# A change to a kernel

A Trainium2 kernel in Tile for eight cores. Each change is traced through the code before it is run; then its result is given, and at the end why.

## The inputs

From the reference program:

~~~python
kernel_name = 'mk_decoder_preln_d1_seqx_r4_e17f54'
~~~

The reference program's inputs, by name, type and shape, before any split over the cores:

~~~text
x: bfloat16 [4, 512, 512]
ctx_2048: bfloat16 [4, 512, 512]
L0_attn_wq: bfloat16 [512, 2048]
L0_attn_wk: bfloat16 [512, 512]
L0_attn_wv: bfloat16 [512, 512]
L0_attn_wo: bfloat16 [2048, 512]
L0_ffn_Wg: bfloat16 [512, 8]
L0_ffn_W1: bfloat16 [8, 512, 704]
L0_ffn_W3: bfloat16 [8, 512, 704]
L0_ffn_W2: bfloat16 [8, 704, 512]
L0_ffn_sw1: bfloat16 [512, 704]
L0_ffn_sw3: bfloat16 [512, 704]
L0_ffn_sw2: bfloat16 [704, 512]
~~~

## The kernel

This version passes the check below.

~~~python
import numpy as np
import ml_dtypes
import concourse.bass as bass
from concourse import mybir
from concourse.masks import make_identity
from concourse.replica_groups import get_cc_xor_peer_info
from concourse.libnrt import logical_to_physical_core_id, get_dma_mask_from_physical, CoreAddress
F32 = mybir.dt.float32
BF = mybir.dt.bfloat16
I32 = mybir.dt.int32
U32 = mybir.dt.uint32
AF = mybir.ActivationFunctionType
ALU = mybir.AluOpType
AX = mybir.AxisListType
POOL = mybir.EngineType.Pool
SPLIT = 2.0 ** 20
SUBN = 1.5 * 2.0 ** 14
GRP = [list(range(8))]
PAIR = [[0, 1], [2, 3], [4, 5], [6, 7]]
MT = [128, 128, 128, 128, 96, 96]
MO = [0, 128, 256, 384, 512, 608]
def input_shard_spec():
    b = ("core_a", "core_b")
    a = ("core_a", "core_b", "hbm")
    return {
        "x": (b, None, None),
        "ctx_2048": (b, None, None),
        "L0_attn_wq": (None, "hbm"),
        "L0_attn_wk": (None, "hbm"),
        "L0_attn_wv": (None, "hbm"),
        "L0_attn_wo": ("hbm", None),
        "L0_ffn_W1": (a, None, None),
        "L0_ffn_W3": (a, None, None),
        "L0_ffn_W2": (a, None, None),
    }
def _rope_table():
    pos = np.arange(512, dtype=np.float32)
    fr = (10000.0 ** (-np.arange(0, 64, 2, dtype=np.float32) / 64)).astype(np.float32)
    th = np.outer(fr, pos).astype(np.float32)
    cs = np.stack([np.cos(th), np.sin(th)], 1)
    return np.tile(cs, (4, 1, 1)).astype(ml_dtypes.bfloat16)
class _InOrder:
    def __init__(self, tc, eng):
        self.tc, self.eng, self.on = tc, eng, False
    def __getattr__(self, name):
        fn = getattr(self.eng, name)
        def call(*a, **k):
            ins = fn(*a, **k)
            return self.tc.keep_in_program_order(ins) if self.on else ins
        return call
def kernel(tc, ins, outs):
    nc = tc.nc
    G, SP = nc.gpsimd, nc.sync
    T, S, V = _InOrder(tc, nc.tensor), _InOrder(tc, nc.scalar), _InOrder(tc, nc.vector)
    pid = nc.partition_id(engines=[mybir.EngineType.DVE])
    par = pid % 2
    with (
        tc.sbuf_pool(name="cst", bufs=1) as cst,
        tc.sbuf_pool(name="big", bufs=1) as big,
        tc.sbuf_pool(name="wrk", bufs=2) as wrk,
        tc.sbuf_pool(name="sml", bufs=4) as sml,
        tc.psum_pool(name="psA", bufs=2) as psA,
        tc.psum_pool(name="psB", bufs=2) as psB,
        tc.psum_pool(name="psC", bufs=2) as psC,
        tc.tile_pool(name="drm", bufs=1, space=bass.MemoryType.DRAM) as drm,
    ):
        xt = big.tile([128, 4, 512], BF, name="xt")
        xsrc = ins["x"][0].rearrange("(n p) d -> p n d", p=128)
        for t in range(4):
            SP.dma_start(out=xt[:, t], in_=xsrc[:, t])
        wk = big.tile([128, 4, 256], BF, name="wk")
        SP.dma_start(out=wk[:], in_=ins["L0_attn_wk"].rearrange("(n p) d -> p n d", p=128))
        cs = cst.tile([128, 2, 512], BF, name="cs")
        SP.dma_start(out=cs[:], in_=nc.inline_tensor(_rope_table(), name="ropetab")[:])
        wq = big.tile([128, 4, 1024], BF, name="wq", tag="wqsel")
        wqs = ins["L0_attn_wq"].rearrange("(n p) d -> p n d", p=128)
        for t in range(4):
            SP.dma_start(out=wq[:, t], in_=wqs[:, t])
        wv = big.tile([128, 4, 256], BF, name="wv")
        SP.dma_start(out=wv[:], in_=ins["L0_attn_wv"].rearrange("(n p) d -> p n d", p=128))
        cx = big.tile([128, 4, 512], BF, name="cx")
        SP.dma_start(out=cx[:], in_=ins["ctx_2048"][0].rearrange("(n p) d -> p n d", p=128))
        wo = big.tile([128, 8, 512], BF, name="wo")
        SP.dma_start(out=wo[:], in_=ins["L0_attn_wo"].rearrange("(n p) d -> p n d", p=128))
        wg = cst.tile([128, 4, 16], BF, name="wg")
        SP.dma_start(out=wg[:, :, 0:8], in_=ins["L0_ffn_Wg"].rearrange("(n p) d -> p n d", p=128))
        def load_ffn(nm, a1, a3, a2):
            w1 = big.tile([128, 4, 704], BF, name=nm + "1")
            SP.dma_start(out=w1[:], in_=a1.rearrange("(n p) d -> p n d", p=128))
            w3 = big.tile([128, 4, 704], BF, name=nm + "3")
            SP.dma_start(out=w3[:], in_=a3.rearrange("(n p) d -> p n d", p=128))
            w2 = big.tile([128, 6, 512], BF, name=nm + "2")
            SP.dma_start(out=w2[:, 0:4], in_=a2[0:512].rearrange("(n p) d -> p n d", p=128))
            SP.dma_start(out=w2[0:96, 4:6], in_=a2[512:704].rearrange("(n p) d -> p n d", p=96))
            return w1, w3, w2
        sw = load_ffn("sw", ins["L0_ffn_sw1"], ins["L0_ffn_sw3"], ins["L0_ffn_sw2"])
        ew = load_ffn("ew", ins["L0_ffn_W1"][0], ins["L0_ffn_W3"][0], ins["L0_ffn_W2"][0])
        ones = cst.tile([128, 512], BF, name="ones")
        V.memset(ones[:], 1.0)
        wrm = psC.tile([128, 512], F32, name="mm")
        for _ in range(17):
            T.matmul(wrm[:], lhsT=ones[:, 0:128], rhs=ones[:], start=True, stop=True)
        ident = cst.tile([128, 128], BF, name="ident")
        make_identity(nc, ident[:])
        vx = big.tile([128, 4, 4, 65], BF, name="vx")
        def rsqrt(y, var, n, eps=1e-5):
            vh = sml.tile([128, n], F32, name="vh%d" % n)
            V.tensor_scalar(vh[:], var, eps, 0.5, ALU.add, ALU.mult)
            V.tensor_scalar(y.bitcast(I32), vh[:].bitcast(I32), -0.5, float(0x5F3759DF - (1 << 22)), ALU.mult, ALU.add)
            for _ in range(2):
                t = sml.tile([128, n], F32, name="nt%d" % n)
                if n == 1:
                    V.scalar_tensor_tensor(t[:], y, vh[:], y, ALU.mult, ALU.mult)
                else:
                    V.tensor_tensor(t[:], y, y, ALU.mult)
                    V.tensor_tensor(t[:], t[:], vh[:], ALU.mult)
                V.scalar_tensor_tensor(y, t[:], 1.5, y, ALU.subtract, ALU.mult)
            return vh
        def ln_stats(src):
            st = sml.tile([128, 6], F32, name="st")
            V.bn_stats(st[:], src)
            mv = sml.tile([128, 2], F32, name="mv")
            V.bn_aggr(mv[:], st[:])
            return mv
        def transpose4(src, dst, both=True):
            tp = psC.tile([128, 4, 128], BF, name="mm")
            for k in range(4):
                T.transpose(tp[:, k], src[:, k * 128:(k + 1) * 128], ident[:])
            if both == "act":
                S.copy(dst, tp[:])
            elif both:
                S.copy(dst[:, 0:2], tp[:, 0:2])
                V.tensor_copy(dst[:, 2:4], tp[:, 2:4])
            else:
                V.tensor_copy(dst, tp[:])
        def e4m3_round(q, d, a, b):
            V.scalar_tensor_tensor(d[:, a:b], q[:, a:b], SPLIT, q[:, a:b], ALU.mult, ALU.subtract)
            V.scalar_tensor_tensor(q[:, a:b], q[:, a:b], SPLIT, d[:, a:b], ALU.mult, ALU.subtract)
            V.tensor_scalar(q[:, a:b], q[:, a:b], SUBN, SUBN, ALU.add, ALU.subtract)
        xnT = big.tile([128, 4, 512], BF, name="xnT", tag="xnh")
        mv4 = cst.tile([128, 4, 2], F32, name="mv4")
        for t in range(4):
            st = sml.tile([128, 6], F32, name="st")
            V.bn_stats(st[:], xt[:, t])
            V.bn_aggr(mv4[:, t], st[:])
        eps = cst.tile([128, 1], F32, name="eps")
        G.memset(eps[:], 1e-5)
        rs4 = cst.tile([128, 4], F32, name="rs4")
        S.activation(rs4[:], mv4[:, :, 1], AF.Sqrt, bias=eps[:])
        V.reciprocal(rs4[:], rs4[:])
        for t in range(4):
            xn = wrk.tile([128, 512], BF, name="xn", bufs=4)
            V.tensor_scalar(xn[:], xt[:, t], mv4[:, t, 0:1], rs4[:, t:t + 1], ALU.subtract, ALU.mult)
            tp = (psC, psB)[t // 2].tile([128, 4, 128], BF, name=("mm", "pv")[t // 2])
            for k in range(4):
                T.transpose(tp[:, k], xn[:, k * 128:(k + 1) * 128], ident[:])
            (S.copy, V.tensor_copy)[t // 2](xnT[:, :, t * 128:(t + 1) * 128], tp[:])
        def proj_rope(lhs, outA, outB):
            ps = psA.tile([128, 2, 512], F32, name="big")
            for hf in range(2):
                for k in range(4):
                    T.matmul(ps[:, hf], lhsT=lhs(k, hf), rhs=xnT[:, k], start=(k == 0), stop=(k == 3))
            ab = wrk.tile([128, 2, 512], BF, name="ab")
            S.copy(ab[:], ps[:])
            c = wrk.tile([128, 2, 512], BF, name="rc")
            s = wrk.tile([128, 2, 512], BF, name="rsn")
            V.tensor_mul(c[:], ab[:], cs[:, 0:1].to_broadcast([128, 2, 512]))
            V.tensor_mul(s[:], ab[:], cs[:, 1:2].to_broadcast([128, 2, 512]))
            V.tensor_sub(outA, c[:, 0], s[:, 1])
            V.tensor_add(outB, c[:, 1], s[:, 0])
        kAB = big.tile([128, 2, 512], BF, name="kAB", tag="kx")
        wkp = big.tile([128, 4, 2, 128], BF, name="wkp")
        wk5 = wk[:].rearrange("p k (g h d) -> p k g h d", g=4, h=2)
        for h in range(2):
            G.tensor_copy(wkp[:, :, h].rearrange("p k (g d) -> p k g d", g=4), wk5[:, :, :, h])
        identf = cst.tile([128, 128], F32, name="identf")
        iot8 = cst.tile([128, 8], F32, name="iot8")
        G.iota(iot8[:], pattern=[[1, 8]], base=0, channel_multiplier=0, allow_small_or_imprecise_dtypes=True)
        own1 = cst.tile([128, 1], F32, name="own1")
        V.tensor_copy(own1[:], iot8[:, bass.ds(par, 1)])
        own0 = cst.tile([128, 1], F32, name="own0")
        V.tensor_scalar(own0[:], own1[:], -1.0, 1.0, ALU.mult, ALU.add)
        V.tensor_copy(identf[:], ident[:])
        V.memset(wg[:, :, 8:9], 1.0 / 512.0)
        ca = cst.tile([128, 16], F32, name="ca")
        V.tensor_reduce(ca[:], cx[:].rearrange("p n (b k) -> p (n b) k", b=4), axis=AX.X, op=ALU.max,
                        apply_absolute_value=True)
        proj_rope(lambda k, hf: wkp[:, k, hf], kAB[:, 0], kAB[:, 1])
        qAB = big.tile([128, 2, 4, 512], BF, name="qAB", tag="qx")
        wqp = big.tile([128, 4, 8, 128], BF, name="wqp", tag="wqx")
        for k in range(4):
            (V.tensor_copy if k == 3 else G.tensor_copy)(
                wqp[:, k].rearrange("p c (g d) -> p c g d", g=4), wq[:, k].rearrange("p (g c d) -> p c g d", g=4, c=8))
        def q_mm(half, jp, ps, parts):
            for jj, hf in parts:
                for k in range(4):
                    T.matmul(ps[:, jj, hf], lhsT=wqp[:, k, 4 * jp + 2 * jj + hf], rhs=xnT[:, k, 256 * half:256 * half + 256],
                             start=(k == 0), stop=(k == 3))
        def q_rope(half, jp, ps):
            tk = slice(256 * half, 256 * half + 256)
            ab = wrk.tile([128, 2, 2, 256], BF, name="ab")
            S.copy(ab[:], ps[:])
            c = wrk.tile([128, 2, 2, 256], BF, name="rc")
            s = wrk.tile([128, 2, 2, 256], BF, name="rsn")
            for z, dst in ((0, c), (1, s)):
                V.tensor_mul(dst[:].rearrange("p j h t -> p (j h) t"), ab[:].rearrange("p j h t -> p (j h) t"),
                             cs[:, z, tk].unsqueeze(1).to_broadcast([128, 4, 256]))
            V.tensor_sub(qAB[:, 0, 2 * jp:2 * jp + 2, tk], c[:, :, 0], s[:, :, 1])
            V.tensor_add(qAB[:, 1, 2 * jp:2 * jp + 2, tk], c[:, :, 1], s[:, :, 0])
        HALVES = ((0, 0), (0, 1), (1, 0), (1, 1))
        T.on = S.on = V.on = True
        for half, jp in ((0, 0), (0, 1), (1, 0)):
            qp = psA.tile([128, 2, 2, 256], F32, name="big")
            q_mm(half, jp, qp, HALVES)
            q_rope(half, jp, qp)
        G.memset(vx[:, :, :, 64:65], 1.0)
        def v_proj(t):
            if True:
                ps = psC.tile([128, 256], F32, name="mm")
                for k in range(4):
                    T.matmul(ps[:], lhsT=xnT[:, k, t * 128:(t + 1) * 128], rhs=wv[:, k], start=(k == 0), stop=(k == 3))
                S.copy(vx[:, t, :, 0:64], ps[:].rearrange("p (g d) -> p g d", g=4))
        pts, ob, oTs = {}, {}, {}
        QI = {1: 0, 3: 1, 0: 2, 2: 3}
        rcs = cst.tile([128, 4, 16], F32, name="rcs")
        KBS = {qb: [qb] + list(range(qb)) for qb in range(4)}
        def scores(qb, kb, gp, warm=0):
            if gp == 0:
                pts[qb, kb] = wrk.tile([128, 4, 4, 128], BF, name="pt", bufs=8)
            sp = psA.tile([128, 2, 512], F32, name="big")
            for _ in range(warm):
                T.matmul(sp[:, 0], lhsT=ones[:, 0:128], rhs=ones[:], start=True, stop=True)
            for hf in range(2):
                for g in (2 * gp, 2 * gp + 1):
                    r = slice(32 * g, 32 * g + 32)
                    T.matmul(sp[:, g % 2], lhsT=kAB[r, hf, kb * 128:(kb + 1) * 128],
                             rhs=qAB[r, hf, :, qb * 128:(qb + 1) * 128], start=(hf == 0), stop=(hf == 1),
                             tile_position=(32 * g, 0))
            sl = pts[qb, kb][:, 2 * gp:2 * gp + 2]
            S.activation(sl.rearrange("p a j q -> p (a j q)"), sp[:].rearrange("p a q -> p (a q)"), AF.Exp, scale=0.125)
            if kb == qb:
                s8 = sl.rearrange("p a j q -> p (a j) q")
                with tc.high_priority():
                    G.affine_select(out=s8, in_=s8, compare_op=ALU.is_ge, fill=0.0, base=0,
                                    pattern=[[0, 8], [1, 128]], channel_multiplier=-1)
        def attn_pv(qb, *gs):
            if 0 in gs:
                ob[qb] = wrk.tile([128, 16, 64], BF, name="o", bufs=2)
            for g in gs:
                pv = psB.tile([128, 4, 65], F32, name="pv")
                for j in range(4):
                    for kb in KBS[qb]:
                        T.matmul(pv[:, j], lhsT=pts[qb, kb][:, g, j], rhs=vx[:, kb, g], start=(kb == qb), stop=(kb == KBS[qb][-1]))
                rc = rcs[:, QI[qb], 4 * g:4 * g + 4]
                V.reciprocal(rc, pv[:, :, 64])
                V.tensor_tensor(ob[qb][:, 4 * g:4 * g + 4], pv[:, :, 0:64], rc.unsqueeze(2).to_broadcast([128, 4, 64]), ALU.mult)
        def attn_tr(qb, *hs, both=False):
            if 0 in hs:
                oTs[qb] = wrk.tile([128, 8, 128], BF, name="oT")
            o2 = ob[qb][:].rearrange("p h d -> p (h d)")
            for h in hs:
                transpose4(o2[:, 512 * h:512 * h + 512], oTs[qb][:, 4 * h:4 * h + 4], both=both)
        wps = {}
        def attn_wo(qb, *cs_, add=True):
            if 0 in cs_:
                wps[qb] = psC.tile([128, 512], F32, name="mm")
            for c in cs_:
                T.matmul(wps[qb][:], lhsT=oTs[qb][:, c], rhs=wo[:, c], start=(c == 0), stop=(c == 7))
            if 7 in cs_:
                attn_fin({3: 0, 1: 0, 2: 1, 0: 1}[qb], {3: 0, 2: 0, 1: 1, 0: 1}[qb], wps[qb], add)
        part = [big.tile([128, 2, 512], BF, name=f"part{i}") for i in range(2)]
        acc = [big.tile([128, 512], F32, name=f"acc{i}") for i in range(2)]
        def attn_fin(i, slot, ps, add=True):
            S.copy(part[i][:, slot], ps[:])
            if add:
                attn_acc(i, slot, ps)
        def attn_acc(i, slot, ps):
            own = (own1, own0)[slot]
            if slot == 1:
                xo = xt[:].rearrange("p a d -> p (a d)")[:, bass.ds((par * 2 + (1 - i)) * 512, 512)]
                V.scalar_tensor_tensor(acc[i][:], ps[:], own[:], xo, ALU.mult, ALU.add)
            else:
                V.scalar_tensor_tensor(acc[i][:], ps[:], own[:], acc[i][:], ALU.mult, ALU.add)
        recvs = [big.tile([128, 512], BF, name=f"recv{i}") for i in range(2)]
        def exchange(i):
            recv = recvs[i]
            with tc.collective(replica_groups=GRP, shared_outs=[recv[:]], sems=1, alternate_barrier_sems=True) as cc:
                (r,) = cc.sems
                for arm in tc.SwitchCoreId([POOL], n=512):
                    p = get_cc_xor_peer_info(arm.logical, 1, node_id_4=arm.node_id_4)
                    cc.remote_dma(recv[:], part[i][:, arm.logical % 2], remote_sem=r, pid=p.peer_pid,
                                  routing_id=p.peer_routing_id, dma_engine_mask=p.peer_dma_mask)
                cc.wait_inc(r, 16, acquire=[recv[:]])
        x2 = big.tile([128, 2, 512], F32, name="x2")
        x3 = [big.tile([128, 512], BF, name=f"x3_{i}") for i in range(2)]
        x3T = big.tile([128, 4, 256], BF, name="x3T")
        rs3 = cst.tile([128, 2], F32, name="rs3")
        l8 = cst.tile([128, 2, 8], F32, name="l8")
        m8 = cst.tile([128, 2, 8], F32, name="m8")
        oh = cst.tile([128, 2, 8], BF, name="oh")
        xall = [big.tile([128, 8, 512], BF, name=f"xall{i}", tag=("wqx", "qx")[i]) for i in range(2)]
        ohall = cst.tile([128, 8, 16], BF, name="ohall")
        hS = big.tile([128, 6, 256], BF, name="hS")
        s2 = [dict(), dict()]
        def std_of(var):
            sd = sml.tile([128, 1], F32, name="sd")
            S.activation(sd[:], var, AF.Sqrt, bias=eps[:])
            return sd
        def s2_x1(i):
            x1 = wrk.tile([128, 512], F32, name="x1")
            (G, V)[i].tensor_tensor(x1[:], acc[i][:], recvs[i][:], ALU.add)
            s2[i]["x1"] = x1
        def s2_stats(i):
            s2[i]["mv"] = ln_stats(s2[i]["x1"][:])
        def s2_scale(i):
            x1, mv = s2[i]["x1"], s2[i]["mv"]
            xc = wrk.tile([128, 512], F32, name="xc", tag="rsn")
            if i:
                sd = std_of(mv[:, 1:2])
                V.tensor_scalar(xc[:], x1[:], mv[:, 0:1], None, ALU.subtract)
                s2_x1b(i)
            else:
                nm = sml.tile([128, 1], F32, name="nm")
                V.tensor_scalar(nm[:], mv[:, 0:1], -1.0, None, ALU.mult)
                S.activation(xc[:], x1[:], AF.Identity, bias=nm[:])
            cl = sml.tile([128, 1], F32, name="cl")
            rs = sml.tile([128, 1], F32, name="rs")
            if not i:
                vh = rsqrt(rs[:], mv[:, 1:2], 1)
                V.tensor_scalar(cl[:], vh[:], rs[:], 2e-4, ALU.mult, ALU.mult)
            am = sml.tile([128, 4], F32, name="am")
            V.tensor_reduce(am[:], xc[:].rearrange("p (b k) -> p b k", b=4), axis=AX.X, op=ALU.max,
                            apply_absolute_value=True)
            if i:
                V.tensor_scalar(cl[:], sd[:], 1e-4, None, ALU.mult)
            ainv = sml.tile([128, 4], F32, name="ainv")
            V.tensor_scalar(ainv[:], am[:], cl[:], 1.0 / 448.0, ALU.max, ALU.mult)
            asc = sml.tile([128, 4], F32, name="asc")
            V.reciprocal(asc[:], ainv[:])
            dsc = sml.tile([128, 4], F32, name="dsc")
            if i:
                V.reciprocal(rs[:], sd[:])
            else:
                V.tensor_scalar(dsc[:], ainv[:], rs[:], None, ALU.mult)
            s2[i].update(xc=xc, ainv=ainv, asc=asc, rs=rs, dsc=dsc, dq=wrk.tile([128, 4, 128], BF, name="adq"))
        def s2_round(i):
            xc, asc = s2[i]["xc"], s2[i]["asc"]
            d = wrk.tile([128, 512], F32, name="qd", tag="ab")
            if i:
                for h in range(2):
                    for b in (2 * h, 2 * h + 1):
                        xb = xc[:, b * 128:(b + 1) * 128]
                        V.tensor_scalar(xb, xb, asc[:, b:b + 1], None, ALU.mult)
                    e4m3_round(xc, d, 256 * h, 256 * h + 256)
                    if h == 0:
                        V.tensor_scalar(s2[i]["dsc"][:], s2[i]["ainv"][:], s2[i]["rs"][:], None, ALU.mult)
                    s2_deq(i, 2 * h, 2 * h + 1)
            else:
                x4 = xc[:].rearrange("p (b k) -> p b k", b=4)
                G.tensor_tensor(x4, x4, asc[:].unsqueeze(2).to_broadcast([128, 4, 128]), ALU.mult)
                c = wrk.tile([128, 512], F32, name="qc", tag="rc")
                V.tensor_scalar(c[:], xc[:], SPLIT + 1.0, None, ALU.mult)
                G.tensor_tensor(d[:], c[:], xc[:], ALU.subtract)
                G.tensor_tensor(xc[:], c[:], d[:], ALU.subtract)
                G.tensor_scalar(xc[:], xc[:], SUBN, SUBN, ALU.add, ALU.subtract)
        def s2_x1b(i):
            x1b = wrk.tile([128, 512], BF, name="x1b")
            S.copy(x1b[:], s2[i]["x1"][:])
            s2[i]["x1b"] = x1b
        def s2_deq(i, *bs):
            dq, xc, dsc = s2[i]["dq"], s2[i]["xc"], s2[i]["dsc"]
            for b in bs:
                xb = xc[:, b * 128:(b + 1) * 128]
                if b < 3 + (1 - i):
                    S.activation(dq[:, b], xb, AF.Copy, scale=dsc[:, b:b + 1])
                else:
                    V.tensor_scalar(dq[:, b], xb, dsc[:, b:b + 1], None, ALU.mult)
        def s2_x1T(i):
            x1T = wrk.tile([128, 4, 128], BF, name="x1T")
            transpose4(s2[i]["x1b"][:], x1T[:], both="act")
            s2[i]["x1T"] = x1T
        def s2_mm(i):
            dT = wrk.tile([128, 4, 128], BF, name="dT")
            transpose4(s2[i]["dq"][:].rearrange("p b k -> p (b k)"), dT[:], both=("act", True)[i])
            x1T = s2[i]["x1T"]
            lg = psB.tile([128, 16], F32, name="pv")
            for k in range(4):
                T.matmul(lg[:, 0:9], lhsT=x1T[:, k], rhs=wg[:, k, 0:9], start=(k == 0), stop=False)
            for k in range(4):
                T.matmul(lg[:, 0:9], lhsT=dT[:, k], rhs=gw[:, k, 0:9], start=False, stop=(k == 3))
            s2[i].update(lg=lg, dT=dT)
        def s2_xattn(i):
            ps = psC.tile([128, 512], F32, name="mm")
            for k in range(4):
                T.matmul(ps[:], lhsT=s2[i]["dT"][:, k], rhs=wT[:, k], start=(k == 0), stop=(k == 3))
            s2[i]["ps"] = ps
        def s2_gate(i):
            lt, lg = 1 - i, s2[i]["lg"]
            nm = sml.tile([128, 1], F32, name="nm")
            V.tensor_scalar(nm[:], lg[:, 8:9], -1.0, None, ALU.mult)
            V.scalar_tensor_tensor(l8[:, lt], cw[:], nm[:], lg[:, 0:8], ALU.mult, ALU.add)
            V.max(m8[:, lt], l8[:, lt])
            i8 = sml.tile([128, 8], U32, name="i8")
            V.max_index(i8[:], m8[:, lt], l8[:, lt])
            ixf = sml.tile([128, 1], F32, name="ixf")
            V.tensor_copy(ixf[:], i8[:, 0:1])
            V.tensor_scalar(oh[:, lt], iot8[:], ixf[:], None, ALU.is_equal)
        def s2_x2(i):
            lt = 1 - i
            V.tensor_tensor(x2[:, lt], s2[i]["x1"][:], s2[i]["ps"][:], ALU.add)
        def s2_x3(i):
            lt = 1 - i
            mv = ln_stats(x2[:, lt])
            sd = std_of(mv[:, 1:2])
            V.reciprocal(rs3[:, lt:lt + 1], sd[:])
            V.tensor_scalar(x3[lt][:], x2[:, lt], mv[:, 0:1], rs3[:, lt:lt + 1], ALU.subtract, ALU.mult)
        def warm(n):
            wm = psA.tile([128, 2, 512], F32, name="big")
            for _ in range(n):
                T.matmul(wm[:, 0], lhsT=ones[:, 0:128], rhs=ones[:], start=True, stop=True)
        def s2_x3T(lt):
            transpose4(x3[lt][:], x3T[:, :, lt * 128:lt * 128 + 128], both="act")
        ustr = cst.tile([128, 128], BF, name="ustr")
        G.memset(ustr[:], 1.0)
        G.affine_select(out=ustr[:], in_=ustr[:], compare_op=ALU.is_gt, fill=0.0, base=0,
                        pattern=[[1, 128]], channel_multiplier=-1)
        em = cst.tile([128, 8], F32, name="em")
        V.tensor_reduce(em[:], identf[:].rearrange("p (t e) -> p e t", e=8), axis=AX.X, op=ALU.add)
        tpre = cst.tile([128, 16, 8], BF, name="tpre")
        V.tensor_copy(tpre[:], em[:].unsqueeze(1).to_broadcast([128, 16, 8]))
        G.affine_select(out=tpre[:], in_=tpre[:], compare_op=ALU.is_gt, fill=0.0, base=0,
                        pattern=[[8, 16], [0, 8]], channel_multiplier=-1)
        iot = cst.tile([128, 256], BF, name="iot")
        G.iota(iot[:], pattern=[[1, 256]], base=1, channel_multiplier=0, allow_small_or_imprecise_dtypes=True)
        GRPS = ((0, 4, 128), (4, 6, 96))
        def ffn_mm(w1, w3, rhs, cols, grp):
            m0, m1, w = GRPS[grp]
            pp = (psA.tile([128, 2, 4, 128], F32, name="big") if grp == 0 else
                  psB.tile([128, 2, 2, 128], F32, name="pv"))
            for a, ww in enumerate((w1, w3)):
                for m in range(m0, m1):
                    for k in range(4):
                        T.matmul(pp[0:w, a, m - m0], lhsT=ww[:, k, MO[m]:MO[m] + w], rhs=rhs[:, k, cols],
                                 start=(k == 0), stop=(k == 3))
            return pp
        def ffn_act(pp, hT, cols, grp):
            m0, m1, w = GRPS[grp]
            n = m1 - m0
            th = wrk.tile([128, 4, 128], F32, name="th", tag="ab")
            S.activation(th[0:w, 0:n], pp[0:w, 0, 0:n], AF.Tanh, scale=0.5)
            u = wrk.tile([128, 4, 128], F32, name="sg", tag="rc")
            V.scalar_tensor_tensor(u[0:w, 0:n], th[0:w, 0:n], 1.0, pp[0:w, 0, 0:n], ALU.add, ALU.mult)
            V.scalar_tensor_tensor(hT[0:w, m0:m1, cols], u[0:w, 0:n], 0.5, pp[0:w, 1, 0:n], ALU.mult, ALU.mult)
        def ffn_up(w1, w3, rhs, hT, cols):
            for grp in range(2):
                ffn_act(ffn_mm(w1, w3, rhs, cols, grp), hT, cols, grp)
        def ffn_down(w2, hT, c):
            ps = psC.tile([128, 512], F32, name="mm")
            for m in range(6):
                T.matmul(ps[:], lhsT=hT[0:MT[m], m, c * 128:(c + 1) * 128], rhs=w2[0:MT[m], m], start=(m == 0), stop=(m == 5))
            return ps
        rt = {}
        def routing():
            warm(6)
            oha = ohall[:].rearrange("p r f -> p (r f)")
            ct = psB.tile([128, 128], F32, name="pv")
            T.matmul(ct[:], lhsT=oha, rhs=ones[:, 0:128], start=True, stop=True)
            cnt = cst.tile([128, 128], BF, name="cnt")
            S.copy(cnt[:], ct[:])
            pos = psB.tile([128, 16, 8], F32, name="pv")
            T.matmul(pos[:].rearrange("p t e -> p (t e)"), lhsT=ustr[:], rhs=oha, start=True, stop=False)
            T.matmul(pos[:].rearrange("p t e -> p (t e)"), lhsT=cnt[:], rhs=tpre[:].rearrange("p t e -> p (t e)"), start=False, stop=True)
            s2_x3T(1)
            pm = cst.tile([128, 16], F32, name="pm")
            V.scalar_tensor_tensor(pm[:].unsqueeze(1), pos[:].rearrange("p t e -> p e t")[:, bass.ds(pid, 1)], 1.0,
                                   ohall[:].rearrange("p r (l e) -> p e (r l)", e=8)[:, bass.ds(pid, 1)], ALU.add, ALU.mult)
            po = cst.tile([128, 2, 8], F32, name="po")
            V.tensor_tensor(po[:].rearrange("p l e -> p (l e)"), pos[:].rearrange("p t e -> p (t e)")[:, bass.ds(pid * 16, 16)],
                            oh[:].rearrange("p l e -> p (l e)"), ALU.mult)
            rt.update(pos=pos, pm=pm, po=po)
        GMAX = 1e26
        flags = {}
        def guard_flag(i):
            rr = rcs[:, 2 * i:2 * i + 2].rearrange("p a h -> p (a h)")
            cl = sml.tile([128, 32], F32, name="gcl")
            V.tensor_scalar(cl[:], rr, 1.0 / GMAX, GMAX, ALU.max, ALU.min)
            ne = sml.tile([128, 32], BF, name="gne")
            V.tensor_tensor(ne[:], cl[:], rr, ALU.not_equal)
            cn = psB.tile([1, 32], F32, name="pv")
            T.matmul(cn[:], lhsT=ones[:, 0:1], rhs=ne[:], start=True, stop=True)
            fl = sml.tile([1, 1], I32, name="gfl")
            V.tensor_reduce(fl[:], cn[:], axis=AX.X, op=ALU.max)
            flags[i] = fl
        def exact_softmax(i):
            rv = nc.values_load(flags[i][0:1, 0:1], min_val=0, max_val=128)
            on = T.on
            T.on = S.on = V.on = False
            with tc.If(rv != 0):
                go = wrk.tile([128, 1280], BF, name="go", tag="pt", bufs=8)
                scs = [wrk.tile([128, 512], F32, name="gsc", tag="pt", bufs=8) for _ in range(2)]
                pps = [wrk.tile([128, 2, 512], BF, name="gp", tag="pt", bufs=8) for _ in range(2)]
                for qb in (1 - i, 3 - i):
                    nk = (qb + 1) * 128
                    ob[qb] = go[:, 0:1024].rearrange("p (h d) -> p h d", h=16)
                    qj = go[:, 1024:1280].rearrange("p (a q) -> p a q", a=2)
                    with tc.For_i(0, 4, 1) as j:
                        V.tensor_copy(qj.unsqueeze(2), qAB[:, :, bass.ds(j, 1), qb * 128:(qb + 1) * 128])
                        for g in range(4):
                            r = slice(32 * g, 32 * g + 32)
                            sp = psA.tile([128, 512], F32, name="big")
                            for hf in range(2):
                                T.matmul(sp[:, 0:nk], lhsT=qj[r, hf],
                                         rhs=kAB[r, hf, 0:nk], start=(hf == 0), stop=(hf == 1), tile_position=(32 * g, 0))
                            sc, pp = scs[g % 2], pps[g % 2]
                            S.copy(sc[:, 0:nk], sp[:, 0:nk])
                            G.affine_select(out=sc[:, nk - 128:nk], in_=sc[:, nk - 128:nk], compare_op=ALU.is_ge,
                                            fill=-3e38, base=0, pattern=[[-1, 128]], channel_multiplier=1)
                            mx = sml.tile([128, 1], F32, name="gmx")
                            V.tensor_reduce(mx[:], sc[:, 0:nk], axis=AX.X, op=ALU.max)
                            V.tensor_scalar(mx[:], mx[:], -0.125, None, ALU.mult)
                            p, pT = pp[:, 0], pp[:, 1].rearrange("p (k q) -> p k q", k=4)
                            S.activation(p[:, 0:nk], sc[:, 0:nk], AF.Exp, bias=mx[:], scale=0.125)
                            tp = psC.tile([128, 4, 128], BF, name="mm")
                            for kb in range(qb + 1):
                                T.transpose(tp[:, kb], p[:, kb * 128:(kb + 1) * 128], ident[:])
                            V.tensor_copy(pT[:, 0:qb + 1], tp[:, 0:qb + 1])
                            pv = psB.tile([128, 65], F32, name="pv")
                            for kb in range(qb + 1):
                                T.matmul(pv[:], lhsT=pT[:, kb], rhs=vx[:, kb, g], start=(kb == 0), stop=(kb == qb))
                            rc = sml.tile([128, 1], F32, name="grc")
                            V.reciprocal(rc[:], pv[:, 64:65])
                            V.tensor_scalar(ob[qb][:, bass.ds(j + 4 * g, 1)].rearrange("p a d -> p (a d)"), pv[:, 0:64], rc[:], None, ALU.mult)
                    attn_tr(qb, 0, 1)
                    attn_wo(qb, *range(8))
            T.on = S.on = V.on = on
        v_proj(0)
        v_proj(1)
        scores(1, 1, 0)
        qp = psA.tile([128, 2, 2, 256], F32, name="big")
        q_mm(1, 1, qp, HALVES)
        q_rope(1, 1, qp)
        scores(1, 1, 1)
        v_proj(2)
        scores(1, 0, 0)
        v_proj(3)
        scores(1, 0, 1)
        cps = psB.tile([16, 128], F32, name="pv")
        T.transpose(cps[:], ca[:], identf[:])
        cm = cst.tile([16, 1], F32, name="cm")
        V.tensor_reduce(cm[:], cps[:], axis=AX.X, op=ALU.max)
        cmb = cst.tile([16, 128], F32, name="cmb")
        V.tensor_copy(cmb[:], cm[:].to_broadcast([16, 128]))
        cwp = psB.tile([128, 8], F32, name="pv")
        for k in range(4):
            T.matmul(cwp[:], lhsT=ones[:, 0:128], rhs=wg[:, k, 0:8], start=(k == 0), stop=(k == 3))
        cw = cst.tile([128, 8], F32, name="cw")
        V.tensor_copy(cw[:], cwp[:])
        scores(3, 3, 0, 1)
        scores(3, 3, 1, 1)
        cps2 = psB.tile([128, 16], F32, name="pv")
        T.matmul(cps2[:], lhsT=cmb[:], rhs=identf[0:16, 0:16], start=True, stop=True)
        cinv = cst.tile([128, 16], F32, name="cinv")
        V.tensor_scalar(cinv[:], cps2[:], 1e-6, 1.0 / 448.0, ALU.max, ALU.mult)
        csc = cst.tile([128, 16], F32, name="csc")
        V.reciprocal(csc[:], cinv[:])
        wT = big.tile([128, 4, 512], BF, name="wT")
        cqa = big.tile([128, 4, 512], F32, name="cqa", tag="wqsel")
        cq, cdq = [], []
        for n in range(4):
            q = cqa[:, n]
            G.tensor_tensor(q.rearrange("p (b k) -> p b k", b=4), cx[:, n].rearrange("p (b k) -> p b k", b=4),
                            csc[:, n * 4:n * 4 + 4].unsqueeze(2).to_broadcast([128, 4, 128]), ALU.mult)
            cq.append(q)
        def ctx_round(n):
            d = wrk.tile([128, 512], F32, name="cd", tag="x1")
            e4m3_round(cq[n], d, 0, 512)
            dq = wrk.tile([128, 512], BF, name="cdq", bufs=4)
            G.tensor_tensor(dq[:].rearrange("p (b k) -> p b k", b=4), cq[n].rearrange("p (b k) -> p b k", b=4),
                            cinv[:, n * 4:n * 4 + 4].unsqueeze(2).to_broadcast([128, 4, 128]), ALU.mult)
            cdq.append(dq)
        attn_pv(1, 0, 1)
        scores(3, 0, 0)
        attn_pv(1, 2, 3)
        scores(3, 0, 1)
        attn_tr(1, 0)
        scores(3, 1, 0)
        attn_tr(1, 1)
        ctx_round(0)
        attn_wo(1, 0, 1)
        scores(3, 1, 1)
        attn_wo(1, 2, 3, 4)
        scores(3, 2, 0)
        ctx_round(1)
        attn_wo(1, 5, 6, 7)
        scores(3, 2, 1)
        scores(0, 0, 0, 1)
        ctx_round(2)
        attn_pv(3, 0)
        scores(0, 0, 1)
        attn_pv(3, 1)
        ctx_round(3)
        scores(2, 2, 0)
        attn_pv(3, 2)
        scores(2, 2, 1)
        attn_pv(3, 3)
        guard_flag(0)
        scores(2, 0, 0)
        attn_tr(3, 0, 1)
        scores(2, 0, 1)
        attn_wo(3, 0, 1, 2, 3)
        scores(2, 1, 0)
        attn_pv(0, 0, 1, 2, 3)
        attn_wo(3, 4, 5, 6, 7)
        scores(2, 1, 1)
        exact_softmax(0)
        exchange(0)
        attn_tr(0, 0, 1, both="act")
        attn_pv(2, 0, 1)
        attn_wo(0, 0, 1, 2, 3)
        attn_pv(2, 2)
        attn_wo(0, 4, 5, 6, 7, add=False)
        attn_pv(2, 3)
        attn_tr(2, 0, 1, both="act")
        guard_flag(1)
        attn_wo(2, 0, 1, 2, 3)
        attn_acc(1, 1, wps[0])
        s2_x1(0)
        s2_stats(0)
        s2_scale(0)
        attn_wo(2, 4, 5, 6, 7, add=False)
        attn_acc(1, 0, wps[2])
        exact_softmax(1)
        exchange(1)
        one = sml.tile([128, 1], F32, name="one")
        V.memset(one[:], 1.0)
        std_of(one[:])
        s2_round(0)
        for n in range(4):
            transpose4(cdq[n][:], wT[:, :, n * 128:(n + 1) * 128], both="act")
        gps = psB.tile([128, 4, 16], F32, name="pv")
        for k in range(4):
            for n in range(4):
                T.matmul(gps[:, k, 0:9], lhsT=cdq[n][:, k * 128:(k + 1) * 128], rhs=wg[:, n, 0:9], start=(n == 0), stop=(n == 3))
        gw = cst.tile([128, 4, 16], BF, name="gw")
        S.copy(gw[:, :, 0:9], gps[:, :, 0:9])
        s2_x1(1)
        s2_stats(1)
        s2_scale(1)
        s2_x1T(1)
        s2_x1b(0)
        s2_x1T(0)
        s2_deq(0, 0, 1, 2, 3)
        s2_round(1)
        s2_mm(0)
        s2_gate(0)
        s2_mm(1)
        s2_xattn(0)
        s2_xattn(1)
        s2_gate(1)
        s2_x2(0)
        s2_x3(0)
        with tc.collective(replica_groups=GRP, shared_outs=[ohall[:], xall[1][:], xall[0][:]], sems=3,
                           alternate_barrier_sems=True) as cc:
            for r, dst, src, pat in zip(cc.sems, (ohall[:], xall[1][:], xall[0][:]),
                                        (oh[:].rearrange("p a e -> p (a e)"), x3[1][:], x3[0][:]), range(3)):
                if pat == 2:
                    s2_x2(1)
                    routing()
                    s2_x3(1)
                inc = cc.remote_dma_broadcast_einops(dst, src, remote_sem=r, repeat="R p f -> S p R f")
                cc.wait_inc(r, inc, acquire=[dst])
        c1 = slice(128, 256)
        def shared_down(lt):
            ps = ffn_down(sw[2], hS, lt)
            V.tensor_tensor(x2[:, lt], x2[:, lt], ps[:], ALU.add)
        pm, po = rt["pm"], rt["po"]
        f0 = ffn_mm(sw[0], sw[1], x3T, c1, 0)
        sel = big.tile([128, 16, 256], BF, name="sel", tag="wqsel")
        order = [2 * r + lt for lt in (1, 0) for r in range(8)]
        for n, t in enumerate(order):
            (G.tensor_scalar if n % 3 == 2 else V.tensor_scalar)(sel[:, t], iot[:], pm[:, t:t + 1], None, ALU.is_equal)
        ffn_act(f0, hS, c1, 0)
        pn = cst.tile([128, 2], F32, name="pn")
        V.tensor_reduce(pn[:], po[:], axis=AX.X, op=ALU.add)
        ohf = cst.tile([128, 2, 8], F32, name="ohf")
        V.tensor_tensor(ohf[:], oh[:], iot8[:].unsqueeze(1).to_broadcast([128, 2, 8]), ALU.mult)
        en = cst.tile([128, 2], F32, name="en")
        V.tensor_reduce(en[:], ohf[:], axis=AX.X, op=ALU.add)
        kp = cst.tile([128, 2], F32, name="kp")
        V.tensor_scalar(kp[:], pn[:], 256.0, None, ALU.is_lt)
        V.tensor_scalar(pn[:], pn[:], 255.0, None, ALU.min)
        V.scalar_tensor_tensor(pn[:], en[:], 256.0, pn[:], ALU.mult, ALU.add)
        fidx = cst.tile([128, 2], U32, name="fidx")
        V.tensor_copy(fidx[:], pn[:])
        gk = cst.tile([128, 2], F32, name="gk")
        for lt in range(2):
            nm = sml.tile([128, 1], F32, name="gnm")
            V.scalar_tensor_tensor(nm[:], m8[:, lt, 0:1], -1.0, rs3[:, lt:lt + 1], ALU.mult, ALU.mult)
            e8 = sml.tile([128, 8], F32, name="e8")
            es = sml.tile([128, 1], F32, name="es")
            S.activation(e8[:], l8[:, lt], AF.Exp, bias=nm[:], scale=rs3[:, lt:lt + 1], accum_out=es[:])
            gt_ = sml.tile([128, 1], F32, name="gt_")
            V.reciprocal(gt_[:], es[:])
            V.tensor_tensor(gk[:, lt:lt + 1], gt_[:], kp[:, lt:lt + 1], ALU.mult)
        xdT = big.tile([128, 4, 256], BF, name="xdT", tag="kx")
        dp = [psB.tile([128, 2, 256], F32, name="pv") for _ in range(2)]
        for n, (lt, r) in enumerate([(lt, r) for lt in (1, 0) for r in range(8)]):
            for k in range(4):
                T.matmul(dp[k // 2][:, k % 2], lhsT=xall[lt][:, r, k * 128:(k + 1) * 128], rhs=sel[:, 2 * r + lt],
                         start=(n == 0 and k % 2 == 0), stop=(n == 15 and k % 2 == 1))
        S.copy(xdT[:, 0:2], dp[0][:])
        V.tensor_copy(xdT[:, 2:4], dp[1][:])
        hE = big.tile([128, 6, 256], BF, name="hE", tag="xnh")
        oeall = drm.tile([2048, 512], BF, name="oeall")
        oev = oeall[:].rearrange("(r s p) f -> s r p f", r=8, s=2)
        oe = [big.tile([128, 512], BF, name=f"oe{c}") for c in range(2)]
        with tc.collective(replica_groups=GRP, shared_outs=[oeall[:]], sems=1, alternate_barrier_sems=True) as cc:
            (r,) = cc.sems
            inc = 0
            cc_ = [slice(c * 128, c * 128 + 128) for c in range(2)]
            pp = [[None, None], [None, None]]
            for c, grp in ((0, 0), (0, 1), (1, 0), (1, 1)):
                pp[c][grp] = ffn_mm(ew[0], ew[1], xdT, cc_[c], grp)
                ffn_act(pp[c][grp], hE, cc_[c], grp)
                if c == 1:
                    ps = ffn_down(ew[2], hE, grp)
                    S.copy(oe[grp][:], ps[:])
                    inc += cc.remote_dma_broadcast_einops(oev[grp], oe[grp][:], remote_sem=r, repeat="R p f -> S R p f")
            T.on = S.on = V.on = False
            s2_x3T(0)
            ffn_act(ffn_mm(sw[0], sw[1], x3T, c1, 1), hS, c1, 1)
            shared_down(1)
            ffn_up(sw[0], sw[1], x3T, hS, slice(0, 128))
            shared_down(0)
            cc.wait_inc(r, inc, acquire=[oeall[:]])
        fin = big.tile([128, 2, 512], BF, name="fin")
        gt = big.tile([128, 2, 512], BF, name="gt")
        for c in range(2):
            G.indirect_dma_start(gt[:, c], None, oeall[:], bass.IndirectOffsetOnAxis(fidx[:, c:c + 1], 0))
            V.scalar_tensor_tensor(fin[:, c], gt[:, c], gk[:, c:c + 1], x2[:, c], ALU.mult, ALU.add)
        with tc.collective(replica_groups=GRP, shared_outs=[xall[0][:], xall[1][:]], sems=2, alternate_barrier_sems=True) as cc:
            for arm in tc.SwitchCoreId([POOL], n=512):
                rank = arm.logical % 8
                if rank == 0:
                    cc.wait_entry_barrier(synchronizes=[xall[0][:], xall[1][:]])
                for c in range(2):
                    if rank:
                        p = get_cc_xor_peer_info(arm.logical, rank, node_id_4=arm.node_id_4)
                        cc.remote_dma(xall[c][:, rank], fin[:, c], remote_sem=cc.sems[c], pid=p.peer_pid,
                                      routing_id=p.peer_routing_id, dma_engine_mask=p.peer_dma_mask)
                    else:
                        n = sum(bin(get_cc_xor_peer_info(arm.logical, x, node_id_4=arm.node_id_4).peer_dma_mask).count("1")
                                for x in range(1, 8))
                        cc.wait_inc(cc.sems[c], n, acquire=[xall[c][:]])
        od = outs[0][:, :, :].rearrange("b (n p) d -> p (b n) d", p=128).rearrange("p (n c) d -> c p n d", c=2)
        for c in range(2):
            S.dma_start(out=od[c][:, 0], in_=fin[:, c])
            SP.dma_start(out=od[c][:, 1:5], in_=xall[c][:, 1:5])
            S.dma_start(out=od[c][:, 5:8], in_=xall[c][:, 5:8])
~~~

## The check

Each version is built for the chip and then run in the instruction-level simulator with its race detector on. The run must end, and the outputs must be finite and agree with the reference within bounds. A version can fail by a data race, a semaphore race, a deadlock, NaN or inf, wrong values, a read of memory that it has not written, or a refusal by the build. The simulator fills memory that was never written with NaN and refuses most reads of bytes that still belong to an earlier tile. Tile gives a tile its slot at its first write; tiles of one tag take their slots in the order in which the code first writes them, while other ready work may be reordered; a deadlock over slots is found when the kernel is built. The race detector takes semaphore waits and drains, with what follows from them, as order. Queue order serves between TensorE's matmuls and transposes, except in the row-tile case below; on another engine it does not order a compute instruction's write after an earlier compute instruction's read, whatever the distance. It also counts as data races, when nothing orders them, two engines on one PSUM bank and 32-partition quadrant, reads included; two matmuls from different row tiles of one tiling mode into one bank and quadrant; and two Pool instructions in which different Q7 cores both read or both write the same 16 partitions, the cores being counted from each operand's start partition. A wait on an engine's compute instruction covers its earlier compute instructions. Most reads of SBUF or PSUM bytes last written under another tensor's name are refused, padding included.

## Change 1, to the kernel above

~~~diff
--- before.py
+++ after.py
@@ -261,8 +261,8 @@
             for h in hs:
                 transpose4(o2[:, 512 * h:512 * h + 512], oTs[qb][:, 4 * h:4 * h + 4], both=both)
         wps = {}
-        def attn_wo(qb, *cs_, add=True):
-            if 0 in cs_:
+        def attn_wo(qb, *cs_, add=True, alloc=True):
+            if 0 in cs_ and alloc:
                 wps[qb] = psC.tile([128, 512], F32, name="mm")
             for c in cs_:
                 T.matmul(wps[qb][:], lhsT=oTs[qb][:, c], rhs=wo[:, c], start=(c == 0), stop=(c == 7))
@@ -381,7 +381,7 @@
             s2[i]["x1T"] = x1T
         def s2_mm(i):
             dT = wrk.tile([128, 4, 128], BF, name="dT")
-            transpose4(s2[i]["dq"][:].rearrange("p b k -> p (b k)"), dT[:], both=("act", True)[i])
+            transpose4(s2[i]["dq"][:].rearrange("p b k -> p (b k)"), dT[:], both="act")
             x1T = s2[i]["x1T"]
             lg = psB.tile([128, 16], F32, name="pv")
             for k in range(4):
@@ -520,7 +520,7 @@
                             V.tensor_scalar(mx[:], mx[:], -0.125, None, ALU.mult)
                             p, pT = pp[:, 0], pp[:, 1].rearrange("p (k q) -> p k q", k=4)
                             S.activation(p[:, 0:nk], sc[:, 0:nk], AF.Exp, bias=mx[:], scale=0.125)
-                            tp = psC.tile([128, 4, 128], BF, name="mm")
+                            tp = psA.tile([128, 4, 128], BF, name="big")
                             for kb in range(qb + 1):
                                 T.transpose(tp[:, kb], p[:, kb * 128:(kb + 1) * 128], ident[:])
                             V.tensor_copy(pT[:, 0:qb + 1], tp[:, 0:qb + 1])
@@ -531,7 +531,7 @@
                             V.reciprocal(rc[:], pv[:, 64:65])
                             V.tensor_scalar(ob[qb][:, bass.ds(j + 4 * g, 1)].rearrange("p a d -> p (a d)"), pv[:, 0:64], rc[:], None, ALU.mult)
                     attn_tr(qb, 0, 1)
-                    attn_wo(qb, *range(8))
+                    attn_wo(qb, *range(8), add=(qb != 2), alloc=(qb != 2))
             T.on = S.on = V.on = on
         v_proj(0)
         v_proj(1)
@@ -625,16 +625,14 @@
         attn_wo(2, 0, 1, 2, 3)
         attn_acc(1, 1, wps[0])
         s2_x1(0)
+        attn_wo(2, 4, 5, 6, 7, add=False)
+        exact_softmax(1)
+        exchange(1)
+        s2_x1b(0)
         s2_stats(0)
         s2_scale(0)
-        attn_wo(2, 4, 5, 6, 7, add=False)
+        s2_round(0)
         attn_acc(1, 0, wps[2])
-        exact_softmax(1)
-        exchange(1)
-        one = sml.tile([128, 1], F32, name="one")
-        V.memset(one[:], 1.0)
-        std_of(one[:])
-        s2_round(0)
         for n in range(4):
             transpose4(cdq[n][:], wT[:, :, n * 128:(n + 1) * 128], both="act")
         gps = psB.tile([128, 4, 16], F32, name="pv")
@@ -643,21 +641,23 @@
                 T.matmul(gps[:, k, 0:9], lhsT=cdq[n][:, k * 128:(k + 1) * 128], rhs=wg[:, n, 0:9], start=(n == 0), stop=(n == 3))
         gw = cst.tile([128, 4, 16], BF, name="gw")
         S.copy(gw[:, :, 0:9], gps[:, :, 0:9])
+        s2_x1T(0)
+        one = sml.tile([128, 1], F32, name="one")
+        V.tensor_scalar(one[:], acc[1][:, 0:1], 0.0, 1.0, ALU.mult, ALU.add)
+        std_of(one[:])
         s2_x1(1)
         s2_stats(1)
         s2_scale(1)
         s2_x1T(1)
-        s2_x1b(0)
-        s2_x1T(0)
         s2_deq(0, 0, 1, 2, 3)
         s2_round(1)
         s2_mm(0)
         s2_gate(0)
+        s2_xattn(0)
+        s2_x2(0)
         s2_mm(1)
-        s2_xattn(0)
         s2_xattn(1)
         s2_gate(1)
-        s2_x2(0)
         s2_x3(0)
         with tc.collective(replica_groups=GRP, shared_outs=[ohall[:], xall[1][:], xall[0][:]], sems=3,
                            alternate_barrier_sems=True) as cc:
@@ -735,7 +735,7 @@
             cc.wait_inc(r, inc, acquire=[oeall[:]])
         fin = big.tile([128, 2, 512], BF, name="fin")
         gt = big.tile([128, 2, 512], BF, name="gt")
-        for c in range(2):
+        for c in (1, 0):
             G.indirect_dma_start(gt[:, c], None, oeall[:], bass.IndirectOffsetOnAxis(fidx[:, c:c + 1], 0))
             V.scalar_tensor_tensor(fin[:, c], gt[:, c], gk[:, c:c + 1], x2[:, c], ALU.mult, ALU.add)
         with tc.collective(replica_groups=GRP, shared_outs=[xall[0][:], xall[1][:]], sems=2, alternate_barrier_sems=True) as cc:
@@ -743,7 +743,7 @@
                 rank = arm.logical % 8
                 if rank == 0:
                     cc.wait_entry_barrier(synchronizes=[xall[0][:], xall[1][:]])
-                for c in range(2):
+                for c in (1, 0):
                     if rank:
                         p = get_cc_xor_peer_info(arm.logical, rank, node_id_4=arm.node_id_4)
                         cc.remote_dma(xall[c][:, rank], fin[:, c], remote_sem=cc.sems[c], pid=p.peer_pid,
@@ -753,7 +753,7 @@
                                 for x in range(1, 8))
                         cc.wait_inc(cc.sems[c], n, acquire=[xall[c][:]])
         od = outs[0][:, :, :].rearrange("b (n p) d -> p (b n) d", p=128).rearrange("p (n c) d -> c p n d", c=2)
-        for c in range(2):
+        for c in (1, 0):
             S.dma_start(out=od[c][:, 0], in_=fin[:, c])
             SP.dma_start(out=od[c][:, 1:5], in_=xall[c][:, 1:5])
             S.dma_start(out=od[c][:, 5:8], in_=xall[c][:, 5:8])
~~~

### Trace

1. Hunks in order.
 - `attn_wo` gains `alloc`; it controls the psC "mm" allocation of `wps[qb]`.
 - `s2_mm` copies both dT tiles on ScalarE (psC tile to SBUF `dT`).
 - In `exact_softmax`, `tp` moves from psC "mm" to psA "big".
 - In `exact_softmax`, `attn_wo` for qb 2 neither allocates nor accumulates.
 - `attn_wo(2, 4..7)`, `exact_softmax(1)` and `exchange(1)` move ahead of `s2_stats(0)`/`s2_scale(0)`; `s2_x1b(0)` comes right after the exchange; `s2_round(0)` precedes `attn_acc(1, 0, wps[2])`.
 - `s2_x1T(0)` moves up; `one` is now computed from `acc[1]`; `s2_xattn(0)` and `s2_x2(0)` come before `s2_mm(1)`.
 - The gather, the final collective and the output loops run c = 1, then 0.

2. `alloc` and values. For i=0 the blocks are (1, 3), so both keep `add=True, alloc=True` and nothing changes. For i=1 they are (0, 2). Block 0 allocates, copies `part[1][:, 1]`, and writes `acc[1] = ps*own0 + xo`. Block 2 writes the outer `wps[2]` from `start=(c == 0)` to `stop=(c == 7)`, then copies `part[1][:, 0]`. After the If, `attn_acc(1, 0, wps[2])` adds slot 0 once. If the guard is not taken, `attn_acc(1, 1, wps[0])` has already seeded `acc[1]`, and `wps[2]` holds the ordinary product. Could slot 0 be counted twice or be lost? No: `add=False` holds at both the outer and the inner call, and a single later call adds it. Both paths give the full sum.

3. Are `wps[2]` bytes defined on both paths? The outer `attn_wo(2, 0..3)` and `attn_wo(2, 4..7)` write all 512 columns before the If. The inner rewrite begins with a starting matmul, which the Trainium skill's PSUM page says clears the bank's written bits for the quadrants written and overwrites. No other accumulation group shares that bank. The outer `S.copy(part[1][:, 0], ps[:])` reads the tile before the inner write, a dependency that Tile tracks. Closed. The inner block does overwrite `wps[0]` in the Python dictionary, but the last outer use, `attn_acc(1, 1, wps[0])`, was emitted earlier.

4. psC slots, bufs=2. `wps[2]` now stays live through the If, since its last reader follows it. First writes inside under "mm" are two `attn_tr(0)` tiles, `wps[0]`, then two `attn_tr(2)` tiles. Suspicion: does one of these need the slot held by `wps[2]`, whose release is outside the If? With allocation from a free pool, one slot remains. tr(0,0) is freed by its vector copy, tr(0,1) takes that slot, then `wps[0]` is freed after the part copy and `attn_acc`, then the two tr(2) tiles, each freed by its copy. One slot suffices.

5. A strict rotation would break step 4, so it needs testing. In the passing kernel the "mm" order is `wps[0]`, tr(2,0), tr(2,1), `wps[2]`. Rotation would put tr(2,1) in the slot of `wps[0]`, to wait for `attn_acc(1, 1, wps[0])` on VectorE. With `V.on`, that sits behind guard_flag(1)'s `V.tensor_reduce(fl[:], cn[:]...)`. That reduce needs `T.matmul(cn[:]...)`, which with `T.on` sits behind tr(2,1). That is a cycle, yet the kernel passes. Slots are therefore taken from whichever is free, and step 4 stands.

6. psA inside the loop. Per g the order is `sp`, then `tp`, with 2 slots of two banks (2 x 4 KiB per partition). `sp` is freed by `S.copy(sc...)`, `tp` by `V.tensor_copy(pT...)`. At each g at most these two are live. No outer psA tile is live: the last scores tile ends with its Exp, and the q tiles were copied out. The BF tile is 1024 bytes and fits. `tp[:, 0:qb+1]` is read exactly where transposes wrote it: 1 block for qb=0, 4 for qb=3.

7. Row tiles: may `sp` for g=1 land in the bank used by g=0 from a different `tile_position`? It may. Reuse requires the release of the earlier tile, which follows ScalarE's read, which waited on the earlier matmul. The second matmul waits on that read, so semaphores order the pair. The same holds around each `tp`, through VectorE's copy. Closed.

8. SBUF tiles under the If. "pt" takes 5 of 8 slots, and all `attn_pv` calls came earlier. "oT" has 2 slots; the outer `attn_wo(2, 4..7)` now precedes the If, so the outer oT readers are all issued before the inner tiles need slots. Nothing inside waits on later code.

9. Engine orders after the If. Pool: exchange(1) needs `part[1]`, written by ScalarE before or inside the If. VectorE: stats(0) needs `x1` from Pool's `s2_x1(0)`, emitted before the If; scale(0); round(0)'s `c` after Pool's multiply; then `attn_acc(1, 0)`. ScalarE: the `x1b` copy, the Identity activation (needs `nm` from VectorE), then the wT copies. TensorE: wT transposes use the one free psC slot, each released by ScalarE. Could Pool's wait in exchange(1) close a cycle through VectorE? It waits for the peer's part, which depends on nothing after the If on either core. No cycle.

10. `one`: `acc[1][:, 0:1]*0 + 1` reads fp32 SBUF written by `attn_acc(1, 0)` just above; it is finite, so 1.0 results. The operand is legal and `std_of(one[:])` takes Sqrt of about 1. Its output is unused, as it was before.

11. Moved s2 calls. `s2_x1b(0)` reads `s2[0]["x1"]`, set before the If; `s2_x1T(0)` reads `x1b` set right after the exchange. `s2_scale(1)` sets `x1b` for 1 before `s2_x1T(1)`. "x1b" and "x1T" each have 2 slots and two tiles. The tags rsn, ab and rc are first written in the unchanged order xc(0), qd(0), qc(0), xc(1), qd(1).

12. `s2_xattn(0)` takes psC after the dT(0) tile and is released by `s2_x2(0)` on VectorE, now ahead of `s2_gate(1)`. `s2_mm(1)`'s transpose uses the other slot, released by ScalarE; `s2_xattn(1)` takes whichever frees. Its reader `s2_x2(1)` comes in the collective. In psB, `lg`(0) is freed by gate(0), `lg`(1) by gate(1), so `routing` finds slots. `gw`, `wT` and `cw` are written before use. `both="act"` gives `S.copy(dst, tp[:])` over all of dT, a legal PSUM read.

13. Final loops. `fin[:, 1]` needs `gt[:, 1]`, `gk[:, 1:2]` and `x2[:, 1]`; `shared_down(1)` finishes earlier. Senders use `cc.sems[c]` with `xall[c]`; rank 0 waits on the same `cc.sems[c]` for the same n before acquiring `xall[c]`. Swapping c changes neither a count nor which increments meet a wait. The output DMAs read `xall[c]` after that acquire; `od[c]` keeps its index.

14. Weighing: no fault survives. The riskiest new access is the write to outer `wps[2]` inside the If while it holds one of two psC slots. It is closed by `tp = psA.tile(...)`, `alloc=(qb != 2)`, and the free-slot behaviour shown in step 5. The remaining doubt is builder handling of a tile held across the conditional. The forecast is a pass.

Verdict before the run: it passes the check (chance of passing: 87 in 100).

### Result

The version passed the check.

## Why change 1 passed

A near version deadlocked:

~~~text
concourse.bass_interp.DeadlockException: Deadlock detected!
Tile mm_1780 (needed by I-1756, BassTileLoopBlock from kernel.py::506) is waiting for a slot of tag 'mm' (without tag= or offset=, a tile's tag is its name) of pool 'psC' (bufs=2); only 1 of that tag's slots is held (by mm_1723), but this control-flow block can't start until as many are free as its body uses.
If the tiles on a line above must be live at the same time, raise bufs= for their tag or give some of them another tag.
Core 0 deadlocked waiting for tile slot mm_1780 (space=PSUM, bytes=262144, tag=Some("mm_psC_116")) in instruction I-1756
[cut]
~~~

From that version to this one:

~~~diff
--- before.py
+++ after.py
@@ -521,5 +521,5 @@
                             p, pT = pp[:, 0], pp[:, 1].rearrange("p (k q) -> p k q", k=4)
                             S.activation(p[:, 0:nk], sc[:, 0:nk], AF.Exp, bias=mx[:], scale=0.125)
-                            tp = psC.tile([128, 4, 128], BF, name="mm")
+                            tp = psA.tile([128, 4, 128], BF, name="big")
                             for kb in range(qb + 1):
                                 T.transpose(tp[:, kb], p[:, kb * 128:(kb + 1) * 128], ident[:])
~~~

The risky place is `wps[2]`. Its last reader, `attn_acc(1, 0, wps[2])`, now comes after `exact_softmax(1)`, so one of psC's two "mm" slots is held across the If and its loops.

In the near version the For_i body also allocated `tp = psC.tile([128, 4, 128], BF, name="mm")`. The message says `mm_1780`, needed by the BassTileLoopBlock, waits for an "mm" slot of psC (bufs=2) while `mm_1723` holds one, and that the block "can't start until as many are free as its body uses". With one slot held of two, the body must ask for two; its four `g` trips each allocate a `tp`. The two versions differ only in that line, and `wps[2]` is the only "mm" tile written before a loop and read after it, so `mm_1723` is `wps[2]`, whose release lies after the block. The deciding rule comes from the message: a loop block whose body does not use the held tile needs slots free at entry for the tiles first written in its body, up to all `bufs` of the tag, however short-lived they are.

The fix `tp = psA.tile([128, 4, 128], BF, name="big")` leaves no "mm" in the loop body. psA has no live outer tile there, since every scores tile has been read by its Exp. The "mm" tiles of `attn_tr` and `attn_wo` sit in the If but outside the loop, where one free slot served.

In the passing kernel `attn_acc(1, 0, wps[2])` preceded `exact_softmax(1)`, leaving both slots free.

On a chip. No chip run of this version is shown, and a pass in the simulator leaves that open.

The trace in hindsight. The forecast was right. Steps 4, 6 and 14 decided it: `wps[2]` holds an "mm" slot and `tp` uses psA. The reason was incomplete: no step saw that a loop block demands its slots at entry.
Step 8 is right in "all `attn_pv` calls came earlier" for the If of `exact_softmax(1)`, but not for that of `exact_softmax(0)`: `attn_pv(2, ...)` follows `exact_softmax(0)`, with three "pt" tiles still held, and 3 + 5 = 8 just fits. Its "now precedes the If" is false: `attn_wo(2, 4, 5, 6, 7, add=False)` already did.
Step 9 is false in "It waits for the peer's part": `cc.wait_inc` by itself holds no engine.
Step 11's "qd(0), qc(0)" is false: `c` is written before `d`.
The pass settles step 14's doubt about a tile held across the conditional.

To carry over. When a PSUM tile's last read is moved past a Tile loop, check that no tile in the loop body shares its tag unless the slots the body uses remain free at the loop's entry, not merely one at a time.
